# A change to a kernel

A Trainium2 kernel in Tile. Each change is traced through the code before it is run; then its result is given, and at the end why.

## The inputs

The reference program's inputs, by name, type and shape:

~~~text
x: float32 [4, 1024, 1024]
fside_BxSxS_0: float32 [4, 1024, 1024]
cond_512: float32 [4, 256]
L0_cond_w: float32 [1024]
L0_cond_u: float32 [1024]
L0_ffn_weight: float32 [1024, 1024]
L0_ffn_bias: float32 [1024]
~~~

## The kernel

This version passes the check below.

~~~python
from contextlib import ExitStack
import math
import concourse.bass as bass
import concourse.tile as tile
from concourse import mybir
from concourse.masks import make_identity
from concourse._compat import with_exitstack
F32 = mybir.dt.float32
F32R = mybir.dt.float32r
AF = mybir.ActivationFunctionType
ALU = mybir.AluOpType
AX = mybir.AxisListType
E30 = math.exp(30.0)
G_MIN = 2.0**-40
F32_MAX = 3.4028234663852886e38
@with_exitstack
def kernel_body(
    ctx: ExitStack,
    tc: tile.TileContext,
    x: bass.AP,
    kv: bass.AP,
    time_emb: bass.AP,
    w: bass.AP,
    u: bass.AP,
    weight: bass.AP,
    bias: bass.AP,
    out: bass.AP,
):
    nc = tc.nc
    P = 128
    B, T, C = x.shape
    TD = time_emb.shape[1]
    NT = T // P
    NC = C // P
    H = 512
    NH = T // H
    PER = H // P
    const = ctx.enter_context(tc.tile_pool(name="const", bufs=1))
    gpool = ctx.enter_context(tc.tile_pool(name="gpool", bufs=3 * NC))
    rows = ctx.enter_context(tc.tile_pool(name="rows", bufs=2))
    gate_rows = ctx.enter_context(tc.tile_pool(name="gate_rows", bufs=3))
    resid = ctx.enter_context(tc.tile_pool(name="resid", bufs=2))
    work = ctx.enter_context(tc.tile_pool(name="work", bufs=2))
    eu_pool = ctx.enter_context(tc.tile_pool(name="eu_pool", bufs=3))
    own = ctx.enter_context(tc.tile_pool(name="own", bufs=2))
    den_pool = ctx.enter_context(tc.tile_pool(name="den_pool", bufs=3))
    num_pool = ctx.enter_context(tc.tile_pool(name="num_pool", bufs=3))
    ps_c = ctx.enter_context(tc.tile_pool(name="ps_c", bufs=1, space=bass.MemoryType.PSUM))
    ps_k = ctx.enter_context(tc.tile_pool(name="ps_k", bufs=1, space=bass.MemoryType.PSUM))
    ps_g = ctx.enter_context(tc.tile_pool(name="ps_g", bufs=1, space=bass.MemoryType.PSUM))
    ps_o = ctx.enter_context(tc.tile_pool(name="ps_o", bufs=2, space=bass.MemoryType.PSUM))
    ps_t = ctx.enter_context(tc.tile_pool(name="ps_t", bufs=1, space=bass.MemoryType.PSUM))
    k_rows = {}
    sg_rows = {}
    x_res = {}
    x_pairs = {}
    k_ps = {}
    sg_ps = {}
    dens = {}
    nums = {}
    eus = {}
    euks = {}
    gated = {}
    inits = {}
    prods = {}
    z_sb = {}
    turned = {}
    w_rows = {}
    def log_exp_tables():
        nc.scalar.preload_act_table_set("natural_log_exp_and_others")
    def column_block(t, g):
        b, cc = divmod(g, NC)
        return t[b, :, cc * P : (cc + 1) * P].rearrange("(n p) c -> p n c", p=P)
    def load_k(g):
        t = rows.tile([P, NT, P], F32, tag="k_rows", name=f"k_rows_{g}")
        nc.sync.dma_start(out=t, in_=column_block(kv, g))
        k_rows[g] = t
    def load_gate(g):
        t = gate_rows.tile([P, NT, P], F32, tag="sg_rows", name=f"sg_rows_{g}")
        nc.sync.dma_start(out=t, in_=column_block(x, g))
        sg_rows[g] = t
    def act_gate(g):
        nc.scalar.activation(sg_rows[g], sg_rows[g], AF.Sigmoid)
    def group(q):
        b, r = divmod(q, NH * NC)
        h, oc = divmod(r, NC)
        return b, h, oc
    def pair_of(t, q):
        b, h, oc = group(q)
        return t[b, h * H : (h + 1) * H, oc * P : (oc + 2) * P].rearrange(
            "(n p) c -> p n c", p=P
        )
    def hold(q, t):
        x_pairs[q] = t
        x_res[q], x_res[q + 1] = t[:, :, :P], t[:, :, P:]
    def stage(q):
        t = resid.tile([P, PER, 2 * P], F32, tag="x_res", name=f"staged_{q}")
        hold(q, t)
    def store(q):
        nc.sync.dma_start(out=pair_of(out, q), in_=x_pairs[q])
    def add_x(b, n):
        rows = slice(n * P, (n + 1) * P)
        nc.gpsimd.dma_start(
            out=out[b, rows, :], in_=x[b, rows, :], accum_op=ALU.add, max_dma_last_dim=8192
        )
    def column(tag, *shape):
        return const.tile([P, *shape], F32, tag=tag, name=tag)
    ident = column("ident", P)
    make_identity(nc, ident)
    setup = own.tile([P, T], F32, tag="euk", name="setup")
    wub_rows = setup[: 3 * NC, :P]
    ones = setup[:B, P : 2 * P]
    emb = setup[:B, 2 * P : 2 * P + TD]
    tf_col = const.tile([B, 1], F32, tag="tf_col", name="tf_col")
    tf_diag = const.tile([B, B], F32, tag="tf_diag", name="tf_diag")
    wub = column("wub", 3, NC)
    bias_col = wub[:, 2, :]
    half = column("half", B)
    neg_s = column("neg_s", B)
    ew = column("ew", NC)
    dec0 = column("dec0", NC)
    decay = column("decay", B, NC)
    gain = column("gain", B, NC)
    inv_g = column("inv_g", B, NC)
    ln_g = column("ln_g", B, NC)
    u_g = column("u_g", B, NC)
    top = column("top", B, NC)
    floor = column("floor", B, NC)
    bank = ps_c.tile([P, H], F32, tag="bank", name="bank")
    decay_ps = bank[:, : B * NC].rearrange("p (b n) -> p b n", n=NC)
    edge = column("edge", B, NC)
    def scalars_of_batches():
        nc.vector.memset(ones, 1.0)
        nc.vector.tensor_reduce(tf_col, emb, AX.X, ALU.add)
        nc.scalar.activation(tf_col, tf_col, AF.Exp, scale=-1.0)
        nc.vector.tensor_scalar(tf_col, tf_col, 1.0, F32_MAX, ALU.add, ALU.min)
        nc.vector.reciprocal(tf_col, tf_col)
        nc.vector.tensor_scalar(tf_diag, ident[:B, :B], tf_col, None, ALU.mult)
        tf = ps_t.tile([P, B], F32, tag="turned", name="tf")
        nc.tensor.matmul(tf, ones, tf_diag, start=True, stop=True)
        return tf
    def scalars_of_channels():
        wub_ps = ps_g.tile([P, T], F32, tag="sgT", name="wub_ps")
        nc.tensor.transpose(wub_ps[:, : 3 * NC], wub_rows, ident[: 3 * NC, : 3 * NC])
        nc.vector.tensor_copy(wub, wub_ps[:, : 3 * NC].rearrange("p (i n) -> p i n", n=NC))
        nc.scalar.activation(ew, wub[:, 0, :], AF.Exp)
        nc.scalar.activation(dec0, ew, AF.Exp, scale=-1.0)
    def over_batches(t):
        return t.unsqueeze(1).to_broadcast([P, B, NC])
    def scalars_of_both(tf):
        nc.vector.tensor_scalar(half, tf, 0.5, 0.5, ALU.mult, ALU.add)
        nc.vector.tensor_mul(
            decay, over_batches(dec0), half.unsqueeze(2).to_broadcast([P, B, NC])
        )
        nc.vector.tensor_copy(decay_ps, decay)
        nc.gpsimd.tensor_scalar(gain, decay, -1.0, 1.0, ALU.mult, ALU.add)
        nc.gpsimd.tensor_scalar(edge, decay, 1.0, None, ALU.add)
        nc.gpsimd.tensor_mul(gain, gain, edge)
        nc.gpsimd.tensor_scalar(gain, gain, G_MIN, None, ALU.max)
        nc.scalar.activation(ln_g, gain, AF.Ln)
        nc.gpsimd.tensor_sub(u_g, over_batches(wub[:, 1, :]), ln_g)
    def scalars_of_own_terms():
        nc.vector.reciprocal(inv_g, gain)
        nc.gpsimd.tensor_scalar(top, inv_g, E30, None, ALU.mult)
        nc.gpsimd.tensor_mul(edge, decay, inv_g)
        nc.gpsimd.tensor_scalar(floor, inv_g, 1e-8, None, ALU.mult)
    def scalars_needed_late(tf):
        nc.vector.tensor_scalar(neg_s, tf, -0.2, -0.8, ALU.mult, ALU.add)
        nc.gpsimd.tensor_scalar(neg_s, neg_s, 1.0 / C, None, ALU.mult)
    wT = const.tile([P, NC, C], F32R, tag="wT", name="wT")
    alpha = const.tile([P, NC], F32, tag="alpha", name="alpha")
    out_scale = column("out_scale", B, NC)
    shift = const.tile([P, 1], F32, tag="shift", name="shift")
    def load_weight(oc):
        wr = resid.tile([P, C], F32, tag="x_res", name=f"w_rows_{oc}")
        nc.sync.dma_start(out=wr, in_=weight[oc * P : (oc + 1) * P, :])
        w_rows[oc] = wr
    def prepare_weight(oc):
        wr = w_rows[oc]
        for h in range(NC // PER):
            tr = ps_o.tile([P, PER, P], F32, tag="po", name=f"wtr_{oc}_{h}")
            for j in range(PER):
                ic = h * PER + j
                nc.tensor.transpose(tr[:, j, :], wr[:, ic * P : (ic + 1) * P], ident)
            nc.scalar.activation(
                wT[:, h * PER : (h + 1) * PER, oc * P : (oc + 1) * P],
                tr,
                AF.Sign,
                scale=2.0**100,
                bias=shift,
            )
        nc.scalar.activation(wr, wr, AF.Abs, accum_out=alpha[:, oc : oc + 1])
    def out_scales():
        for b in range(B):
            nc.scalar.activation(
                out_scale[:, b, :], alpha, AF.Copy, scale=neg_s[:, b : b + 1]
            )
    def pe_transpose_k(g):
        kT = ps_k.tile([P, T], F32, tag="kT", name=f"kT_{g}")
        for s in range(NT):
            nc.tensor.transpose(kT[:, s * P : (s + 1) * P], k_rows[g][:, s, :], ident)
        k_ps[g] = kT
    def pe_transpose_gate(g):
        t = ps_g.tile([P, T], F32, tag="sgT", name=f"sgT_{g}")
        for s in range(NT):
            nc.tensor.transpose(t[:, s * P : (s + 1) * P], sg_rows[g][:, s, :], ident)
        sg_ps[g] = t
    def act_exponentials(g):
        b, cc = divmod(g, NC)
        den = den_pool.tile([P, T], F32, tag="den", name=f"den_{g}")
        nc.scalar.activation(den, k_ps[g], AF.Exp)
        dens[g] = den
    def act_own_exponentials(g):
        b, cc = divmod(g, NC)
        eu = eu_pool.tile([P, T], F32, tag="eu", name=f"eu_{g}")
        nc.scalar.activation(eu, k_ps[g], AF.Exp, bias=u_g[:, b, cc : cc + 1])
        eus[g] = eu
    halves = [slice(h * H, (h + 1) * H) for h in range(NH)]
    first_rows = []
    first_ps = []
    def load_first_k():
        for h in range(NH):
            t = rows.tile([P, NT, P], F32, tag="k_rows", name="k_rows_0") if h == 0 else (
                eu_pool.tile([P, NT, P], F32, tag="eu", name="k_rows_0b")
            )
            blocks = slice(h * PER, (h + 1) * PER)
            nc.sync.dma_start(out=t[:, blocks, :], in_=column_block(kv, 0)[:, blocks, :])
            first_rows.append(t)
    def pe_transpose_first_k():
        for h, (pool, tag) in enumerate(((ps_k, "kT"), (ps_g, "sgT"))):
            t = pool.tile([P, T], F32, tag=tag, name=f"kT_0_{h}")
            for i in range(h * PER, (h + 1) * PER):
                nc.tensor.transpose(
                    t[:, i * P : (i + 1) * P], first_rows[h][:, i, :], ident
                )
            first_ps.append(t)
    def act_first_exponentials():
        dens[0] = den_pool.tile([P, T], F32, tag="den", name="den_0")
        for h, ts in enumerate(halves):
            nc.scalar.activation(dens[0][:, ts], first_ps[h][:, ts], AF.Exp)
    def first_numerator(h):
        ts = halves[h]
        if h == 0:
            nums[0] = num_pool.tile([P, T], F32, tag="num", name="num_0")
        num = nums[0]
        nc.vector.scalar_tensor_tensor(
            num[:, ts], dens[0][:, ts], E30, first_ps[h][:, ts], ALU.min, ALU.mult
        )
        nc.vector.tensor_tensor_scan(
            num[:, ts],
            decay_ps[:, 0, :1].to_broadcast([P, H]),
            num[:, ts],
            num[:, H - 1 : H] if h else 0.0,
            ALU.mult,
            ALU.add,
        )
    def first_own_terms():
        eu = eu_pool.tile([P, T], F32, tag="eu", name="eu_0")
        euk = own.tile([P, T], F32, tag="euk", name="euk_0")
        eus[0], euks[0] = eu, euk
        for h, ts in enumerate(halves):
            nc.scalar.activation(
                eu[:, ts], first_ps[h][:, ts], AF.Exp, bias=u_g[:, 0, :1]
            )
            nc.vector.scalar_tensor_tensor(
                euk[:, ts], eu[:, ts], top[:, 0, :1], first_ps[h][:, ts],
                ALU.min, ALU.mult,
            )
    def pool_clamp(g):
        nc.gpsimd.tensor_scalar(dens[g], dens[g], E30, 0.0, ALU.min, ALU.max)
    def dve_numerator_terms(g):
        num = num_pool.tile([P, T], F32, tag="num", name=f"num_{g}")
        nc.vector.scalar_tensor_tensor(num, dens[g], E30, k_ps[g], ALU.min, ALU.mult)
        nums[g] = num
    def dve_own_terms(g):
        b, cc = divmod(g, NC)
        euk = own.tile([P, T], F32, tag="euk", name=f"euk_{g}")
        nc.vector.scalar_tensor_tensor(
            euk, eus[g], top[:, b, cc : cc + 1], k_ps[g], ALU.min, ALU.mult
        )
        euks[g] = euk
    def decay_row(g):
        b, cc = divmod(g, NC)
        return decay_ps[:, b, cc : cc + 1].to_broadcast([P, T])
    def forward(g, t):
        nc.vector.tensor_tensor_scan(t, decay_row(g), t, 0.0, ALU.mult, ALU.add)
    def act_edge(g, t, which):
        b, cc = divmod(g, NC)
        init = work.tile([P, 1], F32, tag=which, name=f"{which}_{g}")
        nc.scalar.activation(
            init, t[:, T - 1 :], AF.Copy, scale=edge[:, b, cc : cc + 1]
        )
        inits[g, which] = init
    def backward(g, t, which):
        back = t[:, ::-1]
        nc.vector.tensor_tensor_scan(
            back, decay_row(g), back, inits[g, which], ALU.mult, ALU.add
        )
    def dma_own_numerator(g):
        nc.gpsimd.dma_start(out=nums[g], in_=euks[g], accum_op=ALU.add)
    def dve_denominator(g, ts=slice(0, T)):
        b, cc = divmod(g, NC)
        nc.vector.scalar_tensor_tensor(
            dens[g][:, ts], eus[g][:, ts], top[:, b, cc : cc + 1], dens[g][:, ts],
            ALU.min, ALU.add,
        )
    def floor_den(g, ts=slice(0, T), engine=nc.gpsimd):
        b, cc = divmod(g, NC)
        engine.tensor_scalar(
            dens[g][:, ts], dens[g][:, ts], F32_MAX, floor[:, b, cc : cc + 1],
            ALU.min, ALU.max,
        )
    def act_log(g, ts=slice(0, T)):
        b, cc = divmod(g, NC)
        nc.scalar.activation(
            eus[g][:, ts], dens[g][:, ts], AF.Ln, scale=gain[:, b, cc : cc + 1]
        )
    def act_reciprocal(g, ts=slice(0, T)):
        b, cc = divmod(g, NC)
        rec = eus[g][:, ts]
        nc.scalar.activation(
            rec, rec, AF.Exp, scale=-1.0, bias=ln_g[:, b, cc : cc + 1]
        )
    def den_product(g, ts=slice(0, T), engine=nc.gpsimd):
        engine.tensor_mul(dens[g][:, ts], dens[g][:, ts], eus[g][:, ts])
    def num_product(g, ts=slice(0, T), engine=nc.gpsimd):
        engine.tensor_mul(nums[g][:, ts], nums[g][:, ts], eus[g][:, ts])
    def dve_newton_gate(g, ts=slice(0, T)):
        den = dens[g][:, ts]
        nc.vector.scalar_tensor_tensor(
            den, den, -2.0, sg_ps[g][:, ts], ALU.add, ALU.mult
        )
    def gated_product(g, ts=slice(0, T), engine=nc.gpsimd):
        engine.tensor_mul(nums[g][:, ts], dens[g][:, ts], nums[g][:, ts])
    def act_hi(g, h):
        t = gpool.tile([P, 2, H], F32R, tag="gated", name=f"gated_{g}_{h}")
        nc.scalar.copy(t[:, 0, :], nums[g][:, h * H : (h + 1) * H])
        gated[divmod(g, NC) + (h,)] = t
    def lo_part(g, h, engine=nc.gpsimd):
        t = gated[divmod(g, NC) + (h,)]
        engine.tensor_sub(
            t[:, 1, :], nums[g][:, h * H : (h + 1) * H], t[:, 0, :].bitcast(F32)
        )
    def pe_product(q, blocks):
        b, h, oc = group(q)
        if q not in prods:
            prods[q] = ps_o.tile([P, H], F32, tag="po", name=f"po_{q}")
        for cc in blocks:
            for i in range(2):
                nc.tensor.matmul(
                    prods[q],
                    wT[:, cc, oc * P : (oc + 1) * P],
                    gated[b, cc, h][:, i, :],
                    start=(cc == 0 and i == 0),
                    stop=(cc == NC - 1 and i == 1),
                )
    def act_scale(q):
        b, h, oc = group(q)
        one = slice(oc, oc + 1)
        z = work.tile([P, H], F32, tag="z", name=f"z_{q}")
        nc.scalar.activation(
            z, prods[q], AF.Identity, scale=out_scale[:, b, one], bias=bias_col[:, one]
        )
        z_sb[q] = z
    def pe_turn(q):
        t = ps_t.tile([P, PER, P], F32, tag="turned", name=f"turned_{q}")
        for s in range(PER):
            nc.tensor.transpose(t[:, s, :], z_sb[q][:, s * P : (s + 1) * P], ident)
        turned[q] = t
    wide = {}
    x_rows = {}
    last = B - 1
    def load_x_rows(n, pool, tag):
        t = pool.tile([P, C], F32, tag=tag, name=f"x_rows_{n}")
        nc.sync.dma_start(out=t, in_=x[last, n * P : (n + 1) * P, :])
        x_rows[n] = t
    def pe_spread(column_of, bank, part):
        for j in range(PER):
            oc = part * PER + j
            nc.tensor.matmul(
                bank[:, j * P : (j + 1) * P],
                column_of(oc).to_broadcast([P, P]),
                ident,
                start=True,
                stop=True,
            )
    def pe_wide_product(n, part, blocks):
        h, s = divmod(n, PER)
        for cc in blocks:
            for i in range(2):
                nc.tensor.matmul(
                    wide[n, part],
                    gated[last, cc, h][:, i, s * P : (s + 1) * P],
                    wT[:, cc, part * H : (part + 1) * H],
                    start=(cc == 0 and i == 0),
                    stop=(cc == NC - 1 and i == 1),
                )
    def dve_add_bias(n):
        nc.vector.tensor_add(x_rows[n], x_rows[n], bias_rows)
    def columns(part):
        return slice(part * H, (part + 1) * H)
    def leave_wide(n, part):
        t = work.tile([P, H], F32, tag="z", name=f"wide_{n}_{part}")
        nc.vector.tensor_mul(t, wide[n, part], alpha_rows[:, columns(part)])
        xs = x_rows[n][:, columns(part)]
        nc.vector.tensor_add(xs, xs, t)
    def store_wide(n, part):
        rows = out[last, n * P : (n + 1) * P, columns(part)]
        nc.sync.dma_start(out=rows, in_=x_rows[n][:, columns(part)])
    def finish_wide(n):
        dve_add_bias(n)
        nc.sync.dma_start(out=out[last, n * P : (n + 1) * P, :], in_=x_rows[n])
    def act_leave(q):
        if q % 2 == 0:
            stage(q)
        nc.scalar.copy(x_res[q], turned[q])
        if q % 2 == 1:
            store(q - 1)
    steps = B * NC
    lag = NC + 1
    front, back = range(NC // 2), range(NC // 2, NC)
    parts = {g: [[] for _ in range(5)] for g in range(steps)}
    for g in range(lag, steps - NC + 1):
        q = 2 * (g - lag)
        parts[g][:4] = [(q, front)], [(q, back)], [(q + 1, front)], [(q + 1, back)]
    q = 2 * NH * NC
    pieces = [(i, part) for i in range(q, q + NH * NC) for part in (front, back)]
    for i, piece in enumerate(pieces):
        g, part = divmod(i + 4, 5)
        parts[steps - NC + g][part] = [piece]
    g = steps - NC + 1
    parts[g][0] = [(q, range(NC // 2, NC - 1))]
    parts[g][1].insert(0, (q, range(NC - 1, NC)))
    adds = {g: [] for g in range(steps + 1)}
    for b in range(B - 1):
        for n in range(NT):
            adds[min((b + 1) * NC + NC - 1 + n, steps)].append((b, n))
    with tc.manual_schedule():
        nc.sync.dma_start(out=emb, in_=time_emb)
        load_first_k()
        for i, v in enumerate((w, u, bias)):
            nc.scalar.dma_start(
                out=wub_rows[i * NC : (i + 1) * NC, :],
                in_=v.rearrange("(n c) -> n c", c=P),
            )
        load_k(1)
        load_gate(0)
        load_gate(1)
        nc.vector.memset(shift, 2.0**-60)
        log_exp_tables()
        tf = scalars_of_batches()
        scalars_of_channels()
        pe_transpose_first_k()
        act_first_exponentials()
        scalars_of_both(tf)
        first_numerator(0)
        scalars_of_own_terms()
        first_numerator(1)
        first_own_terms()
        scalars_needed_late(tf)
        fresh, ready, scaled, leaving = [], [], [], []
        def product(pieces):
            for q, blocks in pieces:
                pe_product(q, blocks)
                if blocks[-1] == NC - 1:
                    fresh.append(q)
        def done():
            while fresh:
                ready.append(fresh.pop(0))
        def scale():
            while ready:
                scaled.append(ready.pop(0))
                act_scale(scaled[-1])
        def turn():
            if scaled:
                leaving.append(scaled.pop(0))
                pe_turn(leaving[-1])
        def leave():
            if leaving:
                act_leave(leaving.pop(0))
        for g in range(steps):
            b, cc = divmod(g, NC)
            final = g == steps - 1
            if g + 2 < steps:
                load_k(g + 2)
                load_gate(g + 2)
            if g < NC:
                load_weight(g)
            if final:
                for n in range(2):
                    load_x_rows(n, rows, "k_rows")
                for n in range(2, 4):
                    load_x_rows(n, gate_rows, "sg_rows")
            if g > 0:
                dve_denominator(g - 1)
                dma_own_numerator(g - 1)
            for i in adds[g]:
                add_x(*i)
            scale()
            done()
            if g > 1:
                act_hi(g - 2, 0)
                act_hi(g - 2, 1)
            product(parts[g][0])
            turn()
            if g > 0:
                floor_den(g - 1)
                act_log(g - 1)
            pool_clamp(g)
            if g > 1:
                lo_part(g - 2, 0)
                lo_part(g - 2, 1)
            if g > 0:
                forward(g, nums[g])
            act_edge(g, nums[g], "edge_num")
            if g > 0:
                act_reciprocal(g - 1)
                den_product(g - 1)
            if g > 0:
                dve_own_terms(g)
            scale()
            done()
            leave()
            if 1 <= g <= NC:
                prepare_weight(g - 1)
            if g == NC:
                out_scales()
            if not final:
                pe_transpose_k(g + 1)
                act_exponentials(g + 1)
                act_own_exponentials(g + 1)
            scale()
            product(parts[g][1])
            turn()
            if final:
                alpha_rows = den_pool.tile([P, C], F32, tag="den", name="alpha_rows")
                for part in range(2):
                    spread = ps_o.tile([P, H], F32, tag="po", name=f"spread_{part}")
                    pe_spread(
                        lambda oc: out_scale[:, last, oc : oc + 1], spread, part
                    )
                    nc.scalar.copy(alpha_rows[:, part * H : (part + 1) * H], spread)
                early = ps_k.tile([P, 2, H], F32, tag="kT", name="early_k")
                for part in range(2):
                    wide[0, part] = early[:, part, :]
                pe_wide_product(0, 0, range(NC - 2))
            backward(g, nums[g], "edge_num")
            if final:
                dma_own_numerator(g)
            if g > 0:
                num_product(g - 1)
            forward(g, dens[g])
            act_edge(g, dens[g], "edge_den")
            leave()
            done()
            scale()
            product(parts[g][2])
            if g > 0:
                dve_newton_gate(g - 1)
            if g > 0 and not final:
                gated_product(g - 1)
            gates = (g + 1, g + 2) if cc % 2 == 1 and not final else ()
            if g == 0:
                gates = (0, 1)
            for i in gates:
                act_gate(i)
            if gates:
                log_exp_tables()
            pe_transpose_gate(g)
            product(parts[g][3])
            turn()
            if parts[g][4]:
                done()
            product(parts[g][4])
            if final:
                pe_wide_product(0, 1, range(NC - 2))
            leave()
            backward(g, dens[g], "edge_den")
            if not final:
                dve_numerator_terms(g + 1)
        g = steps - 1
        bias_rows = own.tile([P, C], F32, tag="euk", name="bias_rows")
        nc.sync.dma_start(out=bias_rows, in_=bias.unsqueeze(0).to_broadcast([P, C]))
        load_x_rows(4, gate_rows, "sg_rows")
        for i in adds[steps]:
            add_x(*i)
        for part in range(2):
            wide[1, part] = ps_o.tile([P, H], F32, tag="po", name=f"early_o_{part}")
            pe_wide_product(1, part, range(NC - 2))
        wide[2, 0] = ps_t.tile([P, H], F32, tag="turned", name="early_t")
        pe_wide_product(2, 0, range(NC - 2))
        wide[2, 1] = bank
        pe_wide_product(2, 1, range(NC - 2))
        for ts in halves:
            dve_denominator(g, ts)
        for ts in halves:
            floor_den(g, ts, nc.vector)
            act_log(g, ts)
        for ts in halves:
            act_reciprocal(g, ts)
        gated_product(g - 1, engine=nc.vector)
        for h in range(NH):
            act_hi(g - 1, h)
        for h, ts in enumerate(halves):
            den_product(g, ts, nc.vector)
            num_product(g, ts, nc.vector)
            dve_newton_gate(g, ts)
            gated_product(g, ts, nc.vector)
            act_hi(g, h)
            lo_part(g - 1, h, nc.vector)
            lo_part(g, h, nc.vector)
        for n in range(5, NT):
            load_x_rows(n, eu_pool, "eu")
        waiting = [(n, part) for n in range(3) for part in range(2)]
        for cc in (NC - 2, NC - 1):
            for i in waiting:
                pe_wide_product(*i, [cc])
        for i in waiting:
            leave_wide(*i)
        early = ps_g.tile([P, 2, H], F32, tag="sgT", name="early_g")
        for part in range(2):
            wide[3, part] = early[:, part, :]
            pe_wide_product(3, part, range(NC))
        for n in range(3):
            finish_wide(n)
        for part in range(2):
            leave_wide(3, part)
        finish_wide(3)
        for n in range(4, NT):
            dve_add_bias(n)
            for part in range(2):
                wide[n, part] = ps_o.tile([P, H], F32, tag="po", name=f"po_{n}_{part}")
                pe_wide_product(n, part, range(NC))
                leave_wide(n, part)
                store_wide(n, part)
_INS = [
    'x', 'fside_BxSxS_0', 'cond_512', 'L0_cond_w', 'L0_cond_u', 'L0_ffn_weight', 'L0_ffn_bias'
]
_OUTS = [((4, 1024, 1024), 'float32')]
def kernel(**inputs):
    import numpy as _np
    import concourse.bacc as _bacc
    import concourse.tile as _tile
    from concourse import mybir as _mybir
    from concourse.bass_utils import run_bass_kernel_spmd as _run
    nc = _bacc.Bacc("TRN2", target_bir_lowering=False, num_devices=1)
    arrays, args = {}, []
    for name in _INS:
        a = _np.ascontiguousarray(inputs[name])
        arrays[f"in_{name}_dram"] = a
        args.append(nc.dram_tensor(f"in_{name}_dram", a.shape, _mybir.dt.from_np(a.dtype), kind="ExternalInput").ap())
    for i, (shape, dtype) in enumerate(_OUTS):
        dt = _mybir.dt.from_np(_np.dtype(dtype))
        args.append(nc.dram_tensor(f"out_{i}_dram", shape, dt, kind="ExternalOutput").ap())
    with _tile.TileContext(nc) as tc:
        kernel_body(tc, *args)
    r = _run(nc, [arrays], core_ids=[0])
    got = tuple(r.results[0][f"out_{i}_dram"] for i in range(len(_OUTS)))
    return got[0]
~~~

## The check

Each version is built for the chip and then run in the instruction-level simulator with its race detector on. The run must end, and the outputs must be finite and agree with the reference within bounds. A version can fail by a data race, a semaphore race, a deadlock, NaN or inf, wrong values, a read of memory that it has not written, or a refusal by the build. The simulator fills memory that was never written with NaN and refuses most reads of bytes that still belong to an earlier tile. Tile gives a tile its slot at its first write; tiles of one tag take their slots in the order in which the code first writes them, while other ready work may be reordered; a deadlock over slots is found when the kernel is built.

## Change 1, to the kernel above

~~~diff
--- before.py
+++ after.py
@@ -99,7 +99,7 @@
     def store(q):
         nc.sync.dma_start(out=pair_of(out, q), in_=x_pairs[q])
     def add_x(b, n):
-        rows = slice(n * P, (n + 1) * P)
+        rows = slice(2 * n * P, 2 * (n + 1) * P)
         nc.gpsimd.dma_start(
             out=out[b, rows, :], in_=x[b, rows, :], accum_op=ALU.add, max_dma_last_dim=8192
         )
@@ -374,36 +374,53 @@
         t = pool.tile([P, C], F32, tag=tag, name=f"x_rows_{n}")
         nc.sync.dma_start(out=t, in_=x[last, n * P : (n + 1) * P, :])
         x_rows[n] = t
-    def pe_spread(column_of, bank, part):
-        for j in range(PER):
-            oc = part * PER + j
-            nc.tensor.matmul(
-                bank[:, j * P : (j + 1) * P],
-                column_of(oc).to_broadcast([P, P]),
-                ident,
-                start=True,
-                stop=True,
-            )
-    def pe_wide_product(n, part, blocks):
+    alpha_dram = nc.dram_tensor("alpha_of_last", (C,), F32, kind="Internal").ap()
+    def store_alpha():
+        nc.sync.dma_start(
+            out=alpha_dram.rearrange("(n p) -> p n", p=P), in_=out_scale[:, last, :]
+        )
+    def load_along_rows(pool, tag, name, values):
+        t = pool.tile([P, C], F32, tag=tag, name=name)
+        nc.sync.dma_start(out=t, in_=values.unsqueeze(0).to_broadcast([P, C]))
+        return t
+    def open_wide(n, part):
+        if n == 2:
+            wide[2, 0] = ps_t.tile([P, H], F32, tag="turned", name="wide_t")
+            wide[2, 1] = bank
+        elif n in (0, 3):
+            pool, tag = (ps_k, "kT") if n == 0 else (ps_g, "sgT")
+            t = pool.tile([P, 2, H], F32, tag=tag, name=f"wide_{n}")
+            wide[n, 0], wide[n, 1] = t[:, 0, :], t[:, 1, :]
+        else:
+            t = ps_o.tile([P, H], F32, tag="po", name=f"wide_{n}_{part}")
+            wide[n, part] = t
+    def pe_wide_columns(t, n, cols, blocks):
         h, s = divmod(n, PER)
         for cc in blocks:
             for i in range(2):
                 nc.tensor.matmul(
-                    wide[n, part],
+                    t,
                     gated[last, cc, h][:, i, s * P : (s + 1) * P],
-                    wT[:, cc, part * H : (part + 1) * H],
+                    wT[:, cc, cols],
                     start=(cc == 0 and i == 0),
                     stop=(cc == NC - 1 and i == 1),
                 )
+    def pe_wide_product(n, part, blocks):
+        if (n, part) not in wide:
+            open_wide(n, part)
+        pe_wide_columns(wide[n, part], n, columns(part), blocks)
     def dve_add_bias(n):
         nc.vector.tensor_add(x_rows[n], x_rows[n], bias_rows)
     def columns(part):
         return slice(part * H, (part + 1) * H)
+    def leave_columns(ps, n, cols):
+        width = cols.stop - cols.start
+        t = work.tile([P, width], F32, tag="z", name=f"wide_{n}_{cols.start}")
+        nc.vector.tensor_mul(t, ps, alpha_rows[:, cols])
+        xs = x_rows[n][:, cols]
+        nc.vector.tensor_add(xs, xs, t)
     def leave_wide(n, part):
-        t = work.tile([P, H], F32, tag="z", name=f"wide_{n}_{part}")
-        nc.vector.tensor_mul(t, wide[n, part], alpha_rows[:, columns(part)])
-        xs = x_rows[n][:, columns(part)]
-        nc.vector.tensor_add(xs, xs, t)
+        leave_columns(wide[n, part], n, columns(part))
     def store_wide(n, part):
         rows = out[last, n * P : (n + 1) * P, columns(part)]
         nc.sync.dma_start(out=rows, in_=x_rows[n][:, columns(part)])
@@ -433,8 +450,8 @@
     parts[g][1].insert(0, (q, range(NC - 1, NC)))
     adds = {g: [] for g in range(steps + 1)}
     for b in range(B - 1):
-        for n in range(NT):
-            adds[min((b + 1) * NC + NC - 1 + n, steps)].append((b, n))
+        for n in range(NT // 2):
+            adds[min((b + 2) * NC + 2 * n, steps)].append((b, n))
     with tc.manual_schedule():
         nc.sync.dma_start(out=emb, in_=time_emb)
         load_first_k()
@@ -484,13 +501,13 @@
             if g + 2 < steps:
                 load_k(g + 2)
                 load_gate(g + 2)
+            else:
+                load_x_rows(g + 2 - steps, rows, "k_rows")
+                load_x_rows(g + 4 - steps, gate_rows, "sg_rows")
             if g < NC:
                 load_weight(g)
             if final:
-                for n in range(2):
-                    load_x_rows(n, rows, "k_rows")
-                for n in range(2, 4):
-                    load_x_rows(n, gate_rows, "sg_rows")
+                alpha_rows = load_along_rows(den_pool, "den", "alpha_rows", alpha_dram)
             if g > 0:
                 dve_denominator(g - 1)
                 dma_own_numerator(g - 1)
@@ -502,6 +519,8 @@
                 act_hi(g - 2, 0)
                 act_hi(g - 2, 1)
             product(parts[g][0])
+            if final:
+                pe_wide_product(1, 0, range(NC - 3))
             turn()
             if g > 0:
                 floor_den(g - 1)
@@ -525,25 +544,19 @@
                 prepare_weight(g - 1)
             if g == NC:
                 out_scales()
+                store_alpha()
             if not final:
                 pe_transpose_k(g + 1)
                 act_exponentials(g + 1)
                 act_own_exponentials(g + 1)
             scale()
             product(parts[g][1])
+            if final:
+                pe_wide_product(1, 0, range(NC - 3, NC - 2))
+                pe_wide_product(0, 0, range(NC - 2))
             turn()
             if final:
-                alpha_rows = den_pool.tile([P, C], F32, tag="den", name="alpha_rows")
-                for part in range(2):
-                    spread = ps_o.tile([P, H], F32, tag="po", name=f"spread_{part}")
-                    pe_spread(
-                        lambda oc: out_scale[:, last, oc : oc + 1], spread, part
-                    )
-                    nc.scalar.copy(alpha_rows[:, part * H : (part + 1) * H], spread)
-                early = ps_k.tile([P, 2, H], F32, tag="kT", name="early_k")
-                for part in range(2):
-                    wide[0, part] = early[:, part, :]
-                pe_wide_product(0, 0, range(NC - 2))
+                pe_wide_product(1, 1, range(NC - 2))
             backward(g, nums[g], "edge_num")
             if final:
                 dma_own_numerator(g)
@@ -579,18 +592,12 @@
             if not final:
                 dve_numerator_terms(g + 1)
         g = steps - 1
-        bias_rows = own.tile([P, C], F32, tag="euk", name="bias_rows")
-        nc.sync.dma_start(out=bias_rows, in_=bias.unsqueeze(0).to_broadcast([P, C]))
+        bias_rows = load_along_rows(own, "euk", "bias_rows", bias)
         load_x_rows(4, gate_rows, "sg_rows")
         for i in adds[steps]:
             add_x(*i)
         for part in range(2):
-            wide[1, part] = ps_o.tile([P, H], F32, tag="po", name=f"early_o_{part}")
-            pe_wide_product(1, part, range(NC - 2))
-        wide[2, 0] = ps_t.tile([P, H], F32, tag="turned", name="early_t")
-        pe_wide_product(2, 0, range(NC - 2))
-        wide[2, 1] = bank
-        pe_wide_product(2, 1, range(NC - 2))
+            pe_wide_product(2, part, range(NC - 2))
         for ts in halves:
             dve_denominator(g, ts)
         for ts in halves:
@@ -617,22 +624,29 @@
                 pe_wide_product(*i, [cc])
         for i in waiting:
             leave_wide(*i)
-        early = ps_g.tile([P, 2, H], F32, tag="sgT", name="early_g")
         for part in range(2):
-            wide[3, part] = early[:, part, :]
             pe_wide_product(3, part, range(NC))
-        for n in range(3):
-            finish_wide(n)
-        for part in range(2):
             leave_wide(3, part)
-        finish_wide(3)
-        for n in range(4, NT):
-            dve_add_bias(n)
+        biased = iter((0, 4, 1, 5, 2, 6, 3))
+        for n in range(4, NT - 1):
             for part in range(2):
-                wide[n, part] = ps_o.tile([P, H], F32, tag="po", name=f"po_{n}_{part}")
                 pe_wide_product(n, part, range(NC))
                 leave_wide(n, part)
-                store_wide(n, part)
+                finish_wide(next(biased))
+        dve_add_bias(NT - 1)
+        finish_wide(next(biased))
+        n = NT - 1
+        for cols, pool, tag in (
+            (slice(0, H), ps_o, "po"),
+            (slice(H, 3 * H // 2), ps_o, "po"),
+            (slice(3 * H // 2, C), ps_k, "kT"),
+        ):
+            bank_of = pool.tile([P, cols.stop - cols.start], F32, tag=tag, name=f"last_{cols.start}")
+            pe_wide_columns(bank_of, n, cols, range(NC))
+            leave_columns(bank_of, n, cols)
+            nc.sync.dma_start(
+                out=out[last, n * P : (n + 1) * P, cols], in_=x_rows[n][:, cols]
+            )
 _INS = [
     'x', 'fside_BxSxS_0', 'cond_512', 'L0_cond_w', 'L0_cond_u', 'L0_ffn_weight', 'L0_ffn_bias'
 ]
~~~

### Trace

1. Hunks in order.
 - `add_x` takes 256 rows of `out` and `x` instead of 128.
 - `pe_spread` goes. `alpha_dram` (DRAM, 1024 fp32), `store_alpha`, `load_along_rows`, `open_wide` (tags `kT`, `po`, `turned`, `sgT`, and `bank`), `pe_wide_columns` and `leave_columns` (tag `z`) come.
 - `adds` gets new steps.
 - x rows 0 to 3 are loaded over steps 30 and 31 (tags `k_rows`, `sg_rows`). `alpha_rows` (tag `den`) is now loaded by DMA at the head of step 31.
 - Row block 1's products move into step 31 (tag `po`).
 - `store_alpha()` follows `out_scales()` at step 8.
 - The tail gets a new order of finishing, and block 7 is split into columns 0:512, 512:768 and 768:1024 (tags `po`, `po`, `kT`).
 Sizes: B=4, NT=NC=8, H=512, PER=4, steps=32.

2. Do the larger adds cover each row once? `slice(2 * n * P, 2 * (n + 1) * P)` for n=0..3 gives 0:256, 256:512, 512:768 and 768:1024. Once each, for three batches.

3. Does each add follow the stores that it accumulates onto? The steps are `min((b + 2) * NC + 2 * n, steps)`.
 - Batch 0: 16, 18, 20, 22. Groups q=0..7 (rows 0:512) are multiplied at steps 9 to 12, and q=8..15 at 13 to 16. The latter leave by about step 17, and their first add is at 20.
 - Batch 1: 24, 26, 28, 30. q=16..23 run at steps 17 to 20 and q=24..31 at 21 to 24; the first add of their rows is at 28.
 - Batch 2: all four at 32, after the loop.
 Does q=47 leave within the loop? Pieces i=26..30 fall in step 30, so 46 ends in part 3 and `(47, front)` is part 4; i=31, `(47, back)`, is step 31 part 0. At step 31: `scale()` takes 46, part 0 finishes 47, `turn()` takes 46, `done()` makes 47 ready, `leave()` takes 46, the next `scale()` takes 47, the next `turn()` and `leave()` finish it. Its `store(46)` therefore precedes `adds[steps]`. The adds overlap the stores' bytes in `out`, and Tile derives those waits from the accesses.

4. Does the doubled add break a DMA rule? Each accumulate names each destination element once and is issued from GpSimd, the only issuer that may accumulate. With `max_dma_last_dim=8192` unchanged, 262144 elements give twice as many pieces as before. That count is small.

5. `alpha_dram`: who writes it, and in which order? `out=alpha_dram.rearrange("(n p) -> p n", p=P), in_=out_scale[:, last, :]` is [128, 8] on both sides, and element n*128+p receives `out_scale[p, 3, n]`. The weight row of channel n*128+p is partition p of `w_rows[n]`, whose sum is `alpha[:, n]`. The order is right. All 1024 elements are written.
 It runs at step 8, after `prepare_weight(7)` and the `out_scales()` ACT writes, a tracked dependency. The read is `alpha_rows = load_along_rows(...)` at step 31, on the same tensor. The Trainium skill, in its DMA page, says that one queue does not order a read after an earlier DMA's write, so a semaphore wait is needed. Tile produces it from the RAW overlap on the DRAM tensor, the mechanism that also orders `add_x` after `store`.

6. Is the strided destination legal? The innermost DRAM step is 128 elements, so each element becomes a descriptor: 8 per partition, 64 data descriptors plus one per engine at k=16. That is far below 65,535. The SBUF side takes partitions from dim 0. It is slow but legal by the page; whether the builder has a guard against such an access is not in the printed lines.

7. Does `store_alpha` block the sync queue for ever? It waits for ACT at step 8, which needs weight 7 (loaded at step 7) and PE transposes already issued. Nothing there needs a later sync DMA.

8. x rows. At g=30: `load_x_rows(0, rows)` and `load_x_rows(2, gate_rows)`; at g=31: 1 and 3. `k_rows` has two slots: x 0 replaces k_30, transposed at step 29, and x 1 replaces k_31, transposed at step 30. `sg_rows` has three: x 2 replaces sg_29 (transposed at 29), x 3 replaces sg_30 (at 30), x 4 after the loop replaces sg_31 (at 31). Every last reader is issued before the load that needs its slot.

9. `alpha_rows` is the fourth `den` after 29, 30 and 31, so it takes den_29's slot. The last use of den_29 is `gated_product(29)` in step 30. The load at the head of step 31 waits only on that.

10. `po` slots in step 31, two of them. The writing order is po_46, po_47, `wide_1_0`, `wide_1_1`.
 - `wide_1_0` opens after part 0. It needs po_46's reader `act_scale(46)`, issued at the head of step 31. That one needs z_44's slot, and 44 was turned in step 30 after part 1. PE does not hold back its own release.
 - `wide_1_1` needs `act_scale(47)`, issued by the `scale()` before part 1. It is issued ahead of the opening, so no cycle arises.

11. Operands of the early products. `range(NC - 3)` is cc=0..4, g=24..28; `lo_part(28, ...)` ran at step 30. cc=5 comes in the second call, after `act_hi(29, ...)` and `lo_part(29, ...)` of step 31. Both halves are written. `start` is set only for cc=0, i=0; the other matmuls between the two calls use other banks, so the written bits survive.

12. `wide_0` in `kT` now opens before `turn()`. kT_31 was last read by `dve_own_terms(31)`, issued earlier in step 31 and independent of `pe_turn(47)`. The later `pe_wide_product(0, 1, ...)` finds its key present, and its half is a whole separate bank.

13. Block 2: the first call sets both keys, `turned` after turned_47 was copied and `bank` after the last scan `backward(31, dens)`. Reads of `decay_ps` precede the write in code, on the same tile. Block 3 opens `sgT` after `dve_newton_gate(31)`.

14. The tail. `biased` is taken at (4,0):0, (4,1):4, (5,0):1, (5,1):5, (6,0):2, (6,1):6, then 3. Seven values, seven takes; block 4, 5 or 6 is finished only after both parts left. Blocks 0 to 3 left before. Block 7: bias first, then products added per column range, each range stored after its add. The ranges tile 0:1024.

15. The three last tiles: 512, 256 and 256 fp32, each within one bank. `last_0` and `last_512` wait for `leave_wide(6, 0)` and `leave_wide(6, 1)`; `last_768` takes `kT` after `leave_wide(0, 1)`. The operands `wT[:, cc, cols]` have the matching widths, and `z` of width 256 fits its slot. `bank_of` does not rebind the name `bank` that the closure reads. PSUM stays at 1+2+2+2+1 = 8 banks.

16. Weighing. No fault follows from the printed lines. The riskiest new access is the DRAM round trip of `alpha_dram`, closed by the tracked overlap between `store_alpha()` at step 8 and the load at step 31; what remains is a builder check on its 4-byte strided writes. The forecast is that the version passes.

Verdict before the run: it passes the check (chance of passing: 86 in 100).

### Result

The version passed the check. It also gave the right result on a Trainium2 chip.

## Why change 1 passed

A near version read memory that it had not written, or went out of bounds:

~~~text
RuntimeError: Attempt to read data for sbuf tensor out_scale_124 (id: 25) accessed memory that's uninitialized
~~~

From that version to this one:

~~~diff
--- before.py
+++ after.py
@@ -502,13 +502,11 @@
                 load_k(g + 2)
                 load_gate(g + 2)
+            else:
+                load_x_rows(g + 2 - steps, rows, "k_rows")
+                load_x_rows(g + 4 - steps, gate_rows, "sg_rows")
             if g < NC:
                 load_weight(g)
-                store_alpha()
             if final:
                 alpha_rows = load_along_rows(den_pool, "den", "alpha_rows", alpha_dram)
-                for n in range(2):
-                    load_x_rows(n, rows, "k_rows")
-                for n in range(2, 4):
-                    load_x_rows(n, gate_rows, "sg_rows")
             if g > 0:
                 dve_denominator(g - 1)
@@ -547,4 +545,5 @@
             if g == NC:
                 out_scales()
+                store_alpha()
             if not final:
                 pe_transpose_k(g + 1)
@@ -628,17 +627,13 @@
         for part in range(2):
             pe_wide_product(3, part, range(NC))
-        for n in range(3):
-            finish_wide(n)
-        for part in range(2):
             leave_wide(3, part)
-        finish_wide(3)
-        for n in range(4, NT):
-            dve_add_bias(n)
-            if n == NT - 1:
-                continue
+        biased = iter((0, 4, 1, 5, 2, 6, 3))
+        for n in range(4, NT - 1):
             for part in range(2):
                 pe_wide_product(n, part, range(NC))
                 leave_wide(n, part)
-                store_wide(n, part)
+                finish_wide(next(biased))
+        dve_add_bias(NT - 1)
+        finish_wide(next(biased))
         n = NT - 1
         for cols, pool, tag in (
~~~

The weakest place is the new path of the per-channel scales through DRAM: `out_scale` → `alpha_dram` → `alpha_rows`. `store_alpha()` reads `out_scale[:, last, :]`, and only `out_scales()` writes that tile, once, at `g == NC`, after `prepare_weight(7)` has filled the last column of `alpha`. In the passing version `store_alpha()` stands directly after `out_scales()`, so Tile has an earlier write to make the DMA wait for. The load at step 31 then overlaps the stored DRAM bytes and waits in turn.

The near version called `store_alpha()` under `if g < NC:`, at the head of steps 0 to 7, all before step 8. A dependency is taken from earlier accesses, so at step 0 there was no write to wait for and the DMA read an unwritten tile. The message names `out_scale_124` as uninitialized, and no other printed reader of `out_scale` precedes its write. The other differing lines move x-row loads and the final stores and touch no `out_scale` byte.

The rule, that a tile must be written in code order before its read, comes from the message and the checker's description. The skill's DMA page adds that only the completion semaphore orders the later DMA read.

The trace in hindsight. Step 5 decided it: writer, position at step 8, index order and the later read were all traced. Step 9 is false in "waits only on that": besides the `den` slot freed by `gated_product(29)`, the load also waits for the DRAM write of `store_alpha()`, as step 5 itself says. The other recounts hold: adds at 16 to 22, 24 to 30 and 32; 64 data descriptors plus one; twice as many pieces as before; 8 banks; seven `biased` values. Steps 4 and 6 rested partly on guesses, "That count is small" and an unseen builder guard on 4-byte strided writes. The simulator and chip results settle both for this shape. The final step kept that guard as its remaining doubt.

To carry over. When a change stores a computed tile to DRAM for a later broadcast load, find the one step that writes the source tile and check that the store stands after it in code order, not merely somewhere before the load.
